# A change to a kernel

A Trainium2 kernel in raw Bass. Each change is traced through the code before it is run; then its result is given, and at the end why.

## The inputs

From the reference program:

~~~python
kernel_name = 'mk_adaln_attn_ffn_d1_seqx_r8_1b65b6'
~~~

The reference program's inputs, by name, type and shape:

~~~text
x: float32 [4, 256, 128]
cond_1024: float32 [4, 128]
L0_cond_w_q: float32 [128, 128]
L0_cond_b_q: float32 [128]
L0_cond_w_k: float32 [128, 128]
L0_cond_b_k: float32 [128]
L0_cond_w_v: float32 [128, 128]
L0_cond_b_v: float32 [128]
L0_cond_w_o: float32 [128, 128]
L0_cond_b_o: float32 [128]
L0_cond_w_f1: float32 [128, 512]
L0_cond_b_f1: float32 [512]
L0_cond_w_f2: float32 [512, 128]
L0_cond_b_f2: float32 [128]
L0_cond_w_ada: float32 [128, 768]
L0_cond_b_ada: float32 [768]
L0_attn_W_dq: float32 [128, 32]
L0_attn_W_uq: float32 [32, 128]
L0_attn_W_dkv: float32 [128, 32]
L0_attn_W_uk: float32 [32, 128]
L0_attn_W_uv: float32 [32, 128]
L0_attn_W_o: float32 [128, 128]
L0_cond2_Wx: float32 [128, 512]
L0_cond2_Wh: float32 [128, 512]
L0_cond2_b: float32 [512]
L0_ffn_w1: float32 [128, 512]
L0_ffn_b1: float32 [512]
L0_ffn_w2: float32 [512, 128]
L0_ffn_b2: float32 [128]
~~~

## The kernel

This version passes the check below. Parts that the changes do not touch are left out, as marked.

~~~python
import math
from contextlib import ExitStack
import concourse.bass as bass
from concourse import mybir
ALU = mybir.AluOpType
ACT = mybir.ActivationFunctionType
AX = mybir.AxisListType
F32 = mybir.dt.float32
F16 = mybir.dt.float16
BF16 = mybir.dt.bfloat16
B, S, D, H = 4, 256, 128, 16
HD = D // H
FF = 512
P = 128
HALVES = S // P
TILES = B * HALVES
GROUP = 4
NG = H // GROUP
FC = FF // P
VP = 32
LN_EXP = "natural_log_exp_and_others"
TANH_EXP = "exp_and_others"
EPS = 1e-7
MAX_TANH_ARG = 1.0 - 1e-5
CLIP = math.atanh(0.9999899864196777)
LN_EPS = 1e-6
TINY = EPS * EPS
SERIES_TO = 0.25
def _beta(a, b):
    return math.exp(math.lgamma(a) + math.lgamma(b) - math.lgamma(a + b))
HEADS_UP = _beta(HD / 2, 0.5) / _beta(D / 2, 0.5)
SCALE = 1.0 / math.sqrt(HD)
MASKED = -1e30
STEPS = 32
CHUNKS = S // STEPS
GW = 4 * B
H_SCALE = 4096.0
W_SCALE = 16.0
A_SCALE = H_SCALE * W_SCALE
def adaln_attention_lstm_ffn(nc, x, cond, w_q, b_q, w_k, b_k, w_v, b_v, w_o, b_o, w_f1, b_f1, w_f2, b_f2,
                             w_ada, b_ada, W_dq, W_uq, W_dkv, W_uk, W_uv, W_o, Wx, Wh, b_g, w1, b1, w2, b2, out):
    with ExitStack() as ctx:
        def sb(name, shape, dt=F32):
            return ctx.enter_context(nc.sbuf_tensor(name, shape, dt))
        def ps(name, shape, dt=F32):
            return ctx.enter_context(nc.psum_tensor(name, shape, dt))
        def sem(name):
            return ctx.enter_context(nc.semaphore(name))
        ident = sb("ident", [P, P])
        identb = sb("identb", [P, P], BF16)
        mask0 = sb("mask0", [P, GROUP, P], BF16)
        mask1 = sb("mask1", [P, 2, S], BF16)
        ones = sb("ones", [1, P])
        cond4 = sb("cond4", [B, D])
        condT = sb("condT", [P, B])
        condB = sb("condB", [P, B, P])
        ada_w = sb("ada_w", [P, 6 * D])
        ada_b = sb("ada_b", [1, 6 * D])
        ada = sb("ada", [P, B, 6, D])
        wqkv = sb("wqkv", [P, 3, D])
# ... lines 61 to 73 left out
        bg = sb("bg", [1, 4, D])
        wha = sb("wha", [P, 4, D], F16)
        whb = sb("whb", [P, 4, D], F16)
        w1s = sb("w1s", [P, FF])
        b1s = sb("b1s", [P, FC])
# ... lines 79 to 84 left out
        v_tm = sb("v_tm", [P, TILES, D])
        x1_tm = sb("x1_tm", [P, TILES, D])
        o_tm = sb("o_tm", [P, TILES, D])
        vT = sb("vT", [P, TILES, P])
        q_tm = sb("q_tm", [P, 3, TILES, H, HD])
        q_sq = sb("q_sq", [P, 3, TILES, H, HD])
        qT = sb("qT", [P, TILES, P])
        kT = sb("kT", [P, TILES, P])
        qz = sb("qz", [P, H, B * S])
        vaug = sb("vaug", [P, TILES, H, VP])
        hn = sb("hn", [P, 3, TILES, H])
        pT = sb("pT", [P, 2, GROUP * S])
        p_mla = pT[:].rearrange("p a (c n) -> p (a c) n", n=512)
        oTs = sb("oTs", [P, 2, S])
        rd = sb("rd", [P, 2, HALVES, GROUP])
        rdm = sb("rdm", [P, 2, GROUP])
        sm = sb("sm", [P, 24, TILES])
        nq = sb("nq", [P, 3, 3 * TILES])
        hn_x = tb[:].rearrange("p t n -> p (t n)")[:, 0:3 * TILES * H]
        hn_t = tb[:].rearrange("p t n -> p (t n)")[:, 512:512 + 3 * TILES * H]
        cT = q_sq[:].rearrange("p a t h d -> p (a t h d)")[0:64, 0:B * S]
        mx = sb("mx", [P, 2, GROUP])
        pt_mla = q_sq[:].rearrange("p a t h d -> p (a t h d)")[:, 1024:2048].rearrange("p (a n) -> p a n", a=2)
        gates = sb("gates", [P, 2, 5 * B])
        so = sb("so", [P, 2, B])
        pr = sb("pr", [P, 2, 2 * B])
        th = sb("th", [P, 2, B])
        ha = sb("ha", [P, 2, B], F16)
        hb = sb("hb", [P, 2, B], F16)
        h0 = sb("h0", [P, B])
        hist = v_tm[:].rearrange("p t n -> p (t n)").rearrange("p (t b) -> p t b", b=B)
# ... lines 116 to 119 left out
        bank = ps("bank", [P, 8, 512])
# ... lines 121 to 126 left out
        ld_xtb = sem("ld_xtb")
        consts = sem("consts")
        zeros = sem("zeros")
        dve = sem("dve_chain")
        act_ch = sem("act_chain")
# ... lines 132 to 137 left out
        roots_out = sem("roots_out")
        ratio_ready = sem("ratio_ready")
        ln_ready = sem("ln_ready")
        v_ready = sem("v_ready")
        v_turned = sem("v_turned")
        vT_ready = sem("vT_ready")
        qkv_mm = sem("qkv_mm")
        qkv_ready = sem("qkv_ready")
        qk_scaled = sem("qk_scaled")
        q_turned = sem("q_turned")
        qT_ready = sem("qT_ready")
        k_turned = sem("k_turned")
        kT_ready = sem("kT_ready")
        qz_group = [sem(f"qz_group{g}") for g in range(NG)]
        vaug_ready = sem("vaug_ready")
        score_mm = sem("score_mm")
        exp_done = sem("exp_done")
        pv_mm = sem("pv_mm")
        o_copied = sem("o_copied")
# ... lines 157 to 199 left out
        th_act = sem("th_act")
        p_ready = sem("p_ready")
        so_ready = sem("so_ready")
        ff_mm = sem("ff_mm")
        gel_ready = sem("gel_ready")
        y_mm = sem("y_mm")
        y_ready = sem("y_ready")
        stored = [sem("stored_even"), sem("stored_odd")]
        block = ctx.enter_context(nc.Block())
        x_tiles = x.rearrange("b (h p) d -> p (b h) d", p=P)
        x_steps = x.rearrange("b (c t) d -> b t c d", t=STEPS)
        out_steps = out.rearrange("b (c t) d -> c t b d", t=STEPS)
        def row(a):
            return a.rearrange("(a n) -> a n", a=1)
        def spread(a):
            return row(a).partition_broadcast(P).rearrange("p a n -> p (a n)") if len(row(a).partition_broadcast(P).shape) == 3 else row(a).partition_broadcast(P)
        def column(a, c):
            return a.rearrange("(c p) -> p c", c=c)
        def flat(a):
            return a.rearrange("p t n -> p (t n)")
        UNITS = [(0, g, b, 0) for g in range(NG) for b in range(B)]
        UNITS += [(1, g, b, i) for g in range(NG) for b in range(B) for i in range(2)]
        GROUPS = [(half, g, b) for half in range(HALVES) for g in range(NG) for b in range(B)]
        FIRST_UNITS = B * NG
        SECOND_UNITS = 2 * B * NG
        TAIL_FROM = 3 * SECOND_UNITS + 6
        FFN_FROM = S // 2
        FFN_EVERY = 16
        def group_of(m):
            return m if m < FIRST_UNITS else FIRST_UNITS + (m - FIRST_UNITS) // 2
        def last_unit(g):
            return g if g < FIRST_UNITS else FIRST_UNITS + 2 * (g - FIRST_UNITS) + 1
        def blocks(m):
            half, g, b, i = UNITS[m]
            if half == 0:
                return [(GROUP * g + j, j, 0) for j in range(GROUP)]
            return [(GROUP * g + 2 * i + j, 2 * i + j, kc) for j in range(2) for kc in range(2)]
        def f1_slot(f, k):
            base = (q_tm if f < 3 else q_sq)
            v = base[:].rearrange("p a t h d -> p (a t h d)")
            o = (f % 3) * B * S + 512 * k + (FF if f == 3 else 0)
            return v[:, o:o + 512]
        @block.sync
        def _(sp):
            sp.dma_start(cond4[:], cond).then_inc(ld_ada, 16)
            sp.dma_start(ada_w[:], w_ada).then_inc(ld_ada, 16)
            sp.dma_start(ada_b[:], row(b_ada)).then_inc(ld_ada, 16)
            sp.dma_start(wqkv[:, 0, :], w_q).then_inc(ld_qkv, 16)
            sp.dma_start(wqkv[:, 1, :], w_k).then_inc(ld_qkv, 16)
            sp.dma_start(wqkv[:, 2, :], w_v).then_inc(ld_qkv, 16)
            sp.dma_start(bqkv[:, 0, :], spread(b_q)).then_inc(ld_qkv, 16)
            sp.dma_start(bqkv[:, 1, :], spread(b_k)).then_inc(ld_qkv, 16)
            sp.dma_start(bqkv[:, 2, :], spread(b_v)).then_inc(ld_qkv, 16)
            sp.dma_start(wo_c[:], w_o).then_inc(ld_cff, 16)
            sp.dma_start(bo_c[:], spread(b_o)).then_inc(ld_cff, 16)
            sp.dma_start(wf1[:], w_f1).then_inc(ld_cff, 16)
            sp.dma_start(bf1_row[:], row(b_f1)).then_inc(ld_cff, 16)
            sp.dma_start(bf1_col[:], column(b_f1, FC), allow_slow_non_contiguous=True).then_inc(ld_cff, 16)
            sp.dma_start(wf2[:], w_f2.rearrange("(c p) d -> p c d", p=P)).then_inc(ld_cff, 16)
            sp.dma_start(bf2[:], spread(b_f2)).then_inc(ld_cff, 16)
            sp.dma_start(wd[:, 0, :], W_dq).then_inc(ld_mla, 16)
            sp.dma_start(wd[:, 1, :], W_dkv).then_inc(ld_mla, 16)
            sp.dma_start(wu[0:32, 0, :], W_uq).then_inc(ld_mla, 16)
            sp.dma_start(wu[32:64, 0, :], W_uk).then_inc(ld_mla, 16)
            sp.dma_start(wu[32:64, 1, :], W_uv).then_inc(ld_mla, 16)
            sp.dma_start(wo_m[:], W_o).then_inc(ld_mla, 16)
            for w_s, w_d in ((wx, Wx), (wh, Wh)):
                src = w_d.rearrange("k (g n) -> k g n", g=4)
                sp.dma_start(w_s[:, 0, :], src[:, 2, :]).then_inc(ld_rnn, 16)
                sp.dma_start(w_s[:, 1:3, :], src[:, 0:2, :]).then_inc(ld_rnn, 16)
                sp.dma_start(w_s[:, 3, :], src[:, 3, :]).then_inc(ld_rnn, 16)
            bsrc = row(b_g).rearrange("a (g n) -> a g n", g=4)
            sp.dma_start(bg[:, 0, :], bsrc[:, 2, :]).then_inc(ld_rnn, 16)
            sp.dma_start(bg[:, 1:3, :], bsrc[:, 0:2, :]).then_inc(ld_rnn, 16)
            sp.dma_start(bg[:, 3, :], bsrc[:, 3, :]).then_inc(ld_rnn, 16)
            sp.dma_start(w1s[:], w1).then_inc(ld_rnn, 16)
            sp.dma_start(b1s[:], column(b1, FC), allow_slow_non_contiguous=True).then_inc(ld_rnn, 16)
            sp.dma_start(w2s[:], w2.rearrange("(c p) d -> p c d", p=P)).then_inc(ld_rnn, 16)
            sp.dma_start(b2s[:], row(b2)).then_inc(ld_rnn, 16)
            for bb in range(B):
                sp.dma_start(x_tb[bb:P:B, :, :], x_steps[bb]).then_inc(ld_xtb, 16)
            sp.wait_ge(zeros, 2)
            sp.wait_ge(qT_ready, 2)
            for h in range(H):
                sp.dma_start(qz[h * HD:(h + 1) * HD, h, :], flat(qT[h * HD:(h + 1) * HD])).then_inc(qz_group[h // GROUP], 16)
            sp.wait_ge(mq_ready, 2)
            sp.wait_ge(score_mm, 2 * B * NG)
            for h in range(H):
                sp.dma_start(qz[h * HD:(h + 1) * HD, h, :], flat(qT[h * HD:(h + 1) * HD])).then_inc(qz_group[h // GROUP], 16)
            for c in range(CHUNKS):
                sp.wait_ge(y_ready, c + 1)
                sp.dma_start(out_steps[c], o_sb[:, c % 2, :]).then_inc(stored[c % 2], 16)
            for k in range(2):
                sp.wait_ge(stored[k], 8 * CHUNKS)
        @block.gpsimd
        def _(pool):
            nc.gpsimd.memset(ident[:], 0.0).then_inc(consts, 1)
            nc.gpsimd.memset(mask0[:], 0.0).then_inc(consts, 1)
            nc.gpsimd.memset(mask1[:], 0.0).then_inc(consts, 1)
            nc.gpsimd.memset(ones[:], 1.0).then_inc(consts, 1)
            pool.wait_ge(consts, 4)
            nc.gpsimd.affine_select(out=ident[:], in_=ident[:], compare_op=ALU.not_equal, fill=1.0, base=0,
                                    pattern=[[-1, P]], channel_multiplier=1).then_inc(consts, 1)
            nc.gpsimd.affine_select(out=mask0[:], in_=mask0[:], compare_op=ALU.is_ge, fill=MASKED, base=0,
                                    pattern=[[0, GROUP], [-1, P]], channel_multiplier=1).then_inc(consts, 1)
            nc.gpsimd.affine_select(out=mask1[:], in_=mask1[:], compare_op=ALU.is_ge, fill=MASKED, base=P,
                                    pattern=[[0, 2], [-1, S]], channel_multiplier=1).then_inc(consts, 1)
            pool.wait_ge(consts, 7)
            nc.gpsimd.tensor_copy(identb[:], ident[:]).then_inc(consts, 1)
            nc.gpsimd.memset(vaug[:], 0.0).then_inc(zeros, 1)
            nc.gpsimd.memset(qz[:], 0.0).then_inc(zeros, 1)
        @block.scalar
        def _(act):
            act.dma_start(x_tm[:], x_tiles).then_inc(ld_x, 16)
            taken = [0, 0]
            def col(k):
                return sm[:, k, :]
            def root(a, y):
                taken[0] += 1
                act.wait_ge(roots_in, taken[0])
                nc.scalar.activation(y, a, ACT.Ln).then_inc(act_ch, 1)
                taken[1] += 1
                act.wait_ge(act_ch, taken[1])
                nc.scalar.activation(y, y, ACT.Exp, scale=-0.5).then_inc(roots_out, 1)
            def front_roots(k):
                root(col(4), col(21))
                act.wait_ge(ratio_ready, k)
                nc.scalar.activation(col(7), col(6), ACT.Ln).then_inc(ln_ready, 1)
                root(col(4), col(21))
            def join_roots(k):
                root(col(23), col(11))
                root(col(23), col(15))
                nc.scalar.preload_act_table_set(TANH_EXP)
                act.wait_ge(tanh_in, k)
                nc.scalar.activation(col(14), col(12), ACT.Tanh).then_inc(tanh_out, 1)
            nc.scalar.preload_act_table_set(LN_EXP)
            front_roots(1)
            for bb in range(B):
                act.wait_ge(ada_mm, bb + 1)
                nc.scalar.activation(ada[:, bb].rearrange("p s d -> p (s d)"),
                                     bank[:, 2 * bb:2 * bb + 2, :].rearrange("p k n -> p (k n)")[:, 0:6 * D], ACT.Copy).then_inc(ada_ready, 1)
            root(col(23), col(10))
            for k in range(2):
                act.wait_ge(v_turned, k + 1)
                nc.scalar.activation(vT[:, 4 * k:4 * k + 4, :].rearrange("p t n -> p (t n)"), bank[:, k, :], ACT.Copy).then_inc(vT_ready, 1)
            act.wait_ge(qkv_ready, TILES)
            nc.scalar.activation(q_sq[:].rearrange("p a t h d -> p (a t h d)"),
                                 q_tm[:].rearrange("p a t h d -> p (a t h d)"), ACT.Square).then_inc(squares, 1)
            root(nq[:, 1, :], nq[:, 0, :])
            root(hn_x, hn[:].rearrange("p a t h -> p (a t h)"))
            for k in range(2):
                act.wait_ge(q_turned, k + 1)
                nc.scalar.activation(qT[:, 4 * k:4 * k + 4, :].rearrange("p t n -> p (t n)"), bank[:, k, :], ACT.Copy).then_inc(qT_ready, 1)
            act.wait_ge(ld_rnn, 16 * 13)
            for w in (wx, bg):
                for g0, g1, f in ((0, 3, .5), (3, 4, 1.)):
                    nc.scalar.mul(w[:, g0:g1, :], w[:, g0:g1, :], A_SCALE * f).then_inc(w_ready, 1)
            for g0, g1, f in ((0, 3, .5), (3, 4, 1.)):
                nc.scalar.mul(wh[:, g0:g1, :], wh[:, g0:g1, :], W_SCALE * f).then_inc(w_ready, 1)
            act.wait_ge(w_ready, 6)
            nc.scalar.activation(wha[:].rearrange("p g n -> p (g n)"), wh[:].rearrange("p g n -> p (g n)"), ACT.Copy).then_inc(w_ready, 1)
            nc.scalar.mul(h0[:], condT[:], H_SCALE).then_inc(w_ready, 1)
            for w in range(2 * B * NG):
                act.wait_ge(score_mm, w + 1)
                if w >= 2:
                    act.wait_ge(pv_mm, w - 1)
                pair = w % 2
                nc.scalar.activation(pT[:, pair, :], bank[:, 2 * pair:2 * pair + 2, :].rearrange("p k n -> p (k n)"),
                                     ACT.Exp, scale=SCALE).then_inc(exp_done, 1)
            for k in range(2):
                act.wait_ge(oT_mm, k + 1)
                nc.scalar.activation(vT[:, 4 * k:4 * k + 4, :].rearrange("p t n -> p (t n)"), bank[:, k, :], ACT.Copy).then_inc(oT_ready, 1)
            join_roots(1)
            nc.scalar.preload_act_table_set(LN_EXP)
            front_roots(2)
            root(col(23), col(10))
            for k in range(2):
                act.wait_ge(v_turned, 3 + k)
                nc.scalar.activation(vT[:, 4 * k:4 * k + 4, :].rearrange("p t n -> p (t n)"), bank[:, k, :], ACT.Copy).then_inc(vT_ready, 1)
            for t in range(TILES):
                act.wait_ge(f1n_mm, t + 1)
                nc.scalar.activation(q_sq[:].rearrange("p a t h d -> p (a t h d)")[:, 0:FF], bank[:, 4 + t % 2, :], ACT.Square,
                                     accum_out=sm[:, 20, t:t + 1]).then_inc(f1_norm, 1)
                act.wait_ge(f1_norm, t + 1)
            root(col(23), col(20))
            join_roots(2)
            for k in range(2):
                act.wait_ge(co_turned, k + 1)
                nc.scalar.activation(vT[:, 4 * k:4 * k + 4, :].rearrange("p t n -> p (t n)"), bank[:, k, :], ACT.Copy).then_inc(co_ready, 1)
            for k in range(2):
                act.wait_ge(c_mm, k + 1)
                nc.scalar.activation(cT[:, 512 * k:512 * k + 512], bank[0:64, 2 + k, :], ACT.Copy).then_inc(c_ready, 1)
            for k in range(2):
                act.wait_ge(u_mm, k + 1)
                nc.scalar.mul(flat(qT[:, 4 * k:4 * k + 4, :]), bank[:, k, :], SCALE).then_inc(mq_ready, 1)
            def m_exp(m):
                act.wait_ge(mx_ready, m + 1)
                if m >= 2:
                    act.wait_ge(mt_mm, m - 1)
                n = P * (UNITS[m][0] + 1)
                for j in range(512 // n):
                    ins = nc.scalar.activation(p_mla[:, m % 2, j * n:(j + 1) * n], bank[:, m % 2, j * n:(j + 1) * n],
                                               ACT.Exp, bias=mx[:, m % 2, j:j + 1])
                ins.then_inc(mp_ready, 1)
            for m in range(FIRST_UNITS):
                m_exp(m)
            def gelu(c):
                act.wait_ge(ff_mm, c + 1)
                if c >= 2:
                    act.wait_ge(y_mm, c - 1)
                for f in range(FC):
                    ins = nc.scalar.activation(gel[:, c % 2, f, :], bank[:, c % 2, f * P:(f + 1) * P], ACT.Gelu,
                                               scale=1.0 / H_SCALE, bias=b1s[:, f:f + 1])
                ins.then_inc(gel_ready, 1)
            def act_jobs(t):
                m, w = divmod(t, 3)
                if w == 0 and 1 <= m <= SECOND_UNITS:
                    yield lambda: m_exp(FIRST_UNITS + m - 1)
                if t >= FFN_FROM and (t - FFN_FROM) % FFN_EVERY == 3 and (t - FFN_FROM) // FFN_EVERY < CHUNKS - 1:
                    yield lambda: gelu((t - FFN_FROM) // FFN_EVERY)
            for t in range(S):
                k = t % 2
                src = bank[:, 6 + (t // STEPS) % 2, (t % STEPS) * GW:(t % STEPS + 1) * GW]
                if t == 0:
                    act.wait_ge(c_new, 1)
                act.wait_ge(gates_mm, t + 1)
                nc.scalar.activation(gates[:, k, 0:GW], src, ACT.Tanh, scale=1.0 / A_SCALE).then_inc(gates_act, 1)
                act.wait_ge(c_new, t + 2)
                nc.scalar.activation(th[:, k, :], gates[:, 1 - k, 4 * B:5 * B], ACT.Tanh, scale=0.5).then_inc(th_act, 1)
                for job in act_jobs(t):
                    job()
            gelu(CHUNKS - 1)
        @block.vector
        def _(vec):
            counts = {}
            def step(ins, signal=None):
                s = dve if signal is None else signal
                ins.then_inc(s, 1)
                counts[id(s)] = counts.get(id(s), 0) + 1
                vec.wait_ge(s, counts[id(s)])
            V = nc.vector
            def wide(a):
                return a.unsqueeze(2).to_broadcast([P, TILES, D])
# ... lines 443 to 448 left out
            def col(k):
                return sm[:, k, :]
            def rsqrt(a, y, t):
                vec.wait_ge(roots_out, counts[id(roots_in)])
                step(V.tensor_tensor(t, y, y, ALU.mult))
                step(V.scalar_tensor_tensor(t, t, -0.5, a, ALU.mult, ALU.mult))
                step(V.scalar_tensor_tensor(y, t, 1.5, y, ALU.add, ALU.mult))
            def front(src, part):
# ... lines 457 to 496 left out
                step(V.tensor_scalar(col(10), col(10), CLIP, 1.0, ALU.mult, ALU.min))
            def join(src, part, dst, signal):
                step(V.tensor_tensor(tb[:], ta[:], ta[:], ALU.mult))
                step(V.tensor_reduce(col(11), tb[:], AX.X, ALU.add))
# ... lines 501 to 535 left out
            for t in range(TILES):
                vec.wait_ge(qkv_mm, t + 1)
                V.scalar_tensor_tensor(q_tm[:, :, t].rearrange("p a h d -> p a (h d)"),
                                       bank[:, 2 + t % 4, 0:3 * D].rearrange("p (a n) -> p a n", a=3), sm[:, 10, t:t + 1],
                                       bqkv[:], ALU.mult, ALU.add).then_inc(qkv_ready, 1)
            vec.wait_ge(squares, 1)
            hn_f = hn[:].rearrange("p a t h -> p (a t) h")
            hn_g = hn[:].rearrange("p a t h -> p (a t h)")
            q_f = q_tm[:].rearrange("p a t h d -> p (a t h) d")
            step(V.tensor_reduce(hn_g, q_sq[:].rearrange("p a t h d -> p (a t h) d"), AX.X, ALU.add))
            step(V.tensor_reduce(nq[:, 0, :], hn_f, AX.X, ALU.add))
            step(V.tensor_scalar(nq[:, 1, :], nq[:, 0, :], TINY, None, ALU.max), roots_in)
            rsqrt(nq[:, 1, :], nq[:, 0, :], nq[:, 2, :])
            step(V.tensor_scalar(nq[:, 0, :], nq[:, 0, :], CLIP, 1.0, ALU.mult, ALU.min))
            step(V.tensor_scalar(nq[:, 0, :], nq[:, 0, :], HEADS_UP, None, ALU.mult))
            step(V.tensor_scalar(hn_x, hn_g, TINY, None, ALU.max), roots_in)
            rsqrt(hn_x, hn_g, hn_t)
            step(V.tensor_scalar(hn_g, hn_g, CLIP, None, ALU.mult))
            step(V.tensor_tensor(hn_f, hn_f, nq[:, 0, :].unsqueeze(2).to_broadcast([P, 3 * TILES, H]), ALU.min))
            n = 2 * TILES * H
            step(V.tensor_tensor(q_f[:, 0:n, :], q_f[:, 0:n, :], hn_g[:, 0:n].unsqueeze(2).to_broadcast([P, n, HD]), ALU.mult), qk_scaled)
            vec.wait_ge(zeros, 2)
            step(V.tensor_tensor(vaug[:].rearrange("p t h v -> p (t h) v")[:, :, 0:HD], q_f[:, n:n + TILES * H, :],
                                 hn_g[:, n:n + TILES * H].unsqueeze(2).to_broadcast([P, TILES * H, HD]), ALU.mult))
            step(V.memset(vaug[:, :, :, HD:HD + 1], HEADS_UP), vaug_ready)
            vec.wait_ge(w_ready, 8)
            step(V.tensor_tensor(whb[:], wh[:], wha[:], ALU.subtract), h_ready)
            for k in range(2):
                vec.wait_ge(k_turned, k + 1)
                V.tensor_copy(flat(kT[:, 4 * k:4 * k + 4, :]), bank[:, 2 + k, :]).then_inc(kT_ready, 1)
            def o_copy(u):
                vec.wait_ge(pv_mm, 2 * u + 2)
                if u >= 2:
                    vec.wait_ge(o_turned, u - 1)
                V.tensor_copy(oTs[:, u % 2, :], bank[:, 4 + u % 2, 0:S]).then_inc(o_copied, 1)
            def o_norm(u):
                vec.wait_ge(o_turned, u + 1)
                g, bb = divmod(u, B)
                tr = bank[:, 6 + u % 2, 0:S].rearrange("p (h j v) -> p h j v", h=HALVES, j=GROUP)
                step(V.reciprocal(rd[:, u % 2], tr[:, :, :, HD]))
                o4 = o_tm[:].rearrange("p t (g j d) -> p t g j d", g=NG, d=HD)
                V.tensor_tensor(o4[:, HALVES * bb:HALVES * bb + HALVES, g], tr[:, :, :, 0:HD],
                                rd[:, u % 2].unsqueeze(3).to_broadcast([P, HALVES, GROUP, HD]), ALU.mult).then_inc(o_normed, 1)
            for u in range(B * NG):
                o_copy(u)
                if u:
                    o_norm(u - 1)
            o_norm(B * NG - 1)
            vec.wait_ge(ld_cff, 16 * 7)
            vec.wait_ge(attn_mm, 1)
            step(V.tensor_tensor(ta[:], bank[:, 2:4, :].rearrange("p k (t n) -> p (k t) n", n=D),
                                 bo_c[:].unsqueeze(1).to_broadcast([P, TILES, D]), ALU.add))
            join(x_tm, 2, x1_tm, dve)
            front(x1_tm, 3)
# ... lines 590 to 605 left out
            for k in range(2):
                vec.wait_ge(u_mm, 3 + k)
                V.tensor_copy(flat(kT[:, 4 * k:4 * k + 4, :]), bank[:, 2 + k, :]).then_inc(mk_ready, 1)
            for k in range(2):
                vec.wait_ge(mv_mm, k + 1)
                V.tensor_copy(vaug[:, 4 * k:4 * k + 4, :, 0:HD], bank[:, 4 + k, :].rearrange("p (t h d) -> p t h d", t=4, h=H)).then_inc(mv_ready, 1)
            def m_max(m):
                half = UNITS[m][0]
                n = P * (half + 1)
                vec.wait_ge(ms_mm, m + 1)
                if m >= 2:
                    vec.wait_ge(mp_ready, m - 1)
                V.tensor_reduce(mx[:, m % 2, 0:512 // n], bank[:, m % 2, :].rearrange("p (j n) -> p j n", n=n), AX.X, ALU.max,
                                negate=True).then_inc(mx_ready, 1)
            def m_weights(m):
                vec.wait_ge(mt_mm, m + 1)
                if m >= 2:
                    vec.wait_ge(mpv_mm, m - 1)
                V.tensor_copy(pt_mla[:, m % 2, :], bank[:, 2 + m % 2, :]).then_inc(mt_ready, 1)
            def m_out(g):
                vec.wait_ge(mpv_mm, last_unit(g) + 1)
                if g >= 2:
                    vec.wait_ge(mo_turned, g - 1)
                V.tensor_copy(oTs[:, g % 2, 0:P], bank[:, 4, 0:P]).then_inc(mo_copied, 1)
            def m_norm(g):
                half, hg, b = GROUPS[g]
                vec.wait_ge(mo_turned, g + 1)
                tr = bank[:, 5, 0:P].rearrange("p (j v) -> p j v", j=GROUP)
                step(V.reciprocal(rdm[:, g % 2], tr[:, :, HD]))
                o4 = o_tm[:].rearrange("p t (g j d) -> p t g j d", g=NG, d=HD)
                V.tensor_tensor(o4[:, HALVES * b + half, hg], tr[:, :, 0:HD],
                                rdm[:, g % 2].unsqueeze(2).to_broadcast([P, GROUP, HD]), ALU.mult).then_inc(mo_normed, 1)
            def m_oT(half):
                vec.wait_ge(moT_mm, half + 1)
                V.tensor_copy(oT[:, half * 512:half * 512 + 512].rearrange("p (t b) -> p t b", b=B),
                              bank[:, 0, :].rearrange("p (b t) -> p t b", b=B)).then_inc(moT_ready, 1)
            def m_x1(half):
                vec.wait_ge(x1_mm, half + 1)
                V.tensor_copy(x1T[:, half * 512:half * 512 + 512], bank[:, 1, :]).then_inc(x1_ready, 1)
# ... lines 645 to 659 left out
            def result(c):
                vec.wait_ge(y_mm, c + 1)
                vec.wait_ge(ld_xtb, 64)
                if c >= 2:
                    vec.wait_ge(stored[c % 2], 16 * (c // 2))
                V.tensor_tensor(o_sb[:, c % 2, :], bank[:, 2 + c % 2, 0:D], x_tb[:, c, :], ALU.add).then_inc(y_ready, 1)
            def vec_jobs(t):
# ... lines 667 to 677 left out
                if t == TAIL_FROM + 10:
                    yield lambda: m_x1(1)
                if t >= FFN_FROM and (t - FFN_FROM) % FFN_EVERY == 12 and (t - FFN_FROM) // FFN_EVERY < CHUNKS - 1:
                    yield lambda: result((t - FFN_FROM) // FFN_EVERY)
            for t in range(S):
                k = t % 2
# ... lines 684 to 691 left out
                V.tensor_tensor(hs, so[:, k, :], th[:, k, :], ALU.mult).then_inc(hist_ready, 1)
                vec.wait_ge(hist_ready, t + 1)
                V.tensor_tensor(hb[:, k, :], hs, ha[:, k, :], ALU.subtract).then_inc(hb_ready, 1)
                for job in vec_jobs(t):
                    job()
            result(CHUNKS - 1)
        @block.tensor
        def _(pe):
            T = nc.tensor
            pe.wait_ge(consts, 8)
            pe.wait_ge(ld_ada, 48)
            T.transpose(bank[:, 0, 0:B], cond4[:], ident[0:B, 0:B]).then_inc(cond_t, 1)
            pe.wait_ge(cond_bc, 1)
            pe.wait_ge(dve, 2)
            for bb in range(B):
                for k, (a, z) in enumerate(((0, 512), (512, 6 * D))):
                    T.matmul(bank[:, 2 * bb + k, 0:z - a], condB[:, bb, :], ada_w[:, a:z], start=True, stop=False)
                    ins = T.matmul(bank[:, 2 * bb + k, 0:z - a], ones[:], ada_b[:, a:z], start=False, stop=True)
                ins.then_inc(ada_mm, 1)
            def turn8(src, base, signal):
                for k in range(2):
                    for t in range(4):
                        ins = T.transpose(bank[:, base + k, t * P:(t + 1) * P], src(4 * k + t), ident[:])
                    ins.then_inc(signal, 1)
            pe.wait_ge(v_ready, 1)
            pe.wait_ge(ada_ready, B)
            turn8(lambda t: v_tm[:, t, :], 0, v_turned)
            pe.wait_ge(ld_qkv, 96)
            for t in range(TILES):
                pe.wait_ge(vT_ready, 1 + t // 4)
                if t >= 4:
                    pe.wait_ge(qkv_ready, t - 3)
                T.matmul(bank[:, 2 + t % 4, 0:3 * D], vT[:, t, :], wqkv[:].rearrange("p a n -> p (a n)"), start=True, stop=True).then_inc(qkv_mm, 1)
            pe.wait_ge(qk_scaled, 1)
            turn8(lambda t: q_tm[:, 0, t].rearrange("p h d -> p (h d)"), 0, q_turned)
            turn8(lambda t: q_tm[:, 1, t].rearrange("p h d -> p (h d)"), 2, k_turned)
            def scores(w):
                u, kc = divmod(w, 2)
                g, bb = divmod(u, B)
                if w >= 2:
                    pe.wait_ge(exp_done, w - 1)
                for j in range(2):
                    h = GROUP * g + 2 * j
                    ins = T.matmul(bank[:, 2 * (w % 2) + j, :], kT[:, HALVES * bb + kc, :], qz[:, h:h + 2, bb * S:(bb + 1) * S],
                                   start=True, stop=True)
                ins.then_inc(score_mm, 1)
            def values(w):
                u, kc = divmod(w, 2)
                g, bb = divmod(u, B)
                pe.wait_ge(exp_done, w + 1)
                if kc == 0 and u >= 2:
                    pe.wait_ge(o_copied, u - 1)
                for j in range(GROUP):
                    ins = T.matmul(bank[VP * j:VP * j + VP, 4 + u % 2, 0:S], vaug[:, HALVES * bb + kc, GROUP * g + j, :],
                                   pT[:, w % 2, j * S:(j + 1) * S], start=(kc == 0), stop=(kc == 1), tile_position=(0, VP * j))
                ins.then_inc(pv_mm, 1)
            def o_turn(u):
                pe.wait_ge(o_copied, u + 1)
                if u >= 2:
                    pe.wait_ge(o_normed, u - 1)
                for half in range(HALVES):
                    ins = T.transpose(bank[:, 6 + u % 2, half * P:(half + 1) * P], oTs[:, u % 2, half * P:(half + 1) * P], ident[:])
                ins.then_inc(o_turned, 1)
            pe.wait_ge(qT_ready, 2)
            pe.wait_ge(kT_ready, 2)
            pe.wait_ge(qz_group[0], 16 * GROUP)
            pe.wait_ge(vaug_ready, 1)
            N = 2 * B * NG
            scores(0)
            for w in range(N):
                if w + 1 < N:
                    if (w + 1) % (2 * B) == 0:
                        pe.wait_ge(qz_group[(w + 1) // (2 * B)], 16 * GROUP)
                    scores(w + 1)
                values(w)
                if w % 2 == 0 and w >= 2:
                    o_turn(w // 2 - 1)
            o_turn(B * NG - 1)
            pe.wait_ge(o_normed, B * NG)
            turn8(lambda t: o_tm[:, t, :], 0, oT_mm)
            pe.wait_ge(ld_cff, 16 * 7)
            for t in range(TILES):
                pe.wait_ge(oT_ready, 1 + t // 4)
                ins = T.matmul(bank[:, 2 + t // 4, (t % 4) * P:(t % 4 + 1) * P], vT[:, t, :], wo_c[:], start=True, stop=True)
            ins.then_inc(attn_mm, 1)
            pe.wait_ge(v_ready, 2)
            turn8(lambda t: v_tm[:, t, :], 0, v_turned)
            pe.wait_ge(vT_ready, 4)
            for f in range(FC):
                for k in range(2):
# ... lines 782 to 784 left out
                    T.matmul(bank[:, 2 + i % 2, :], wf1[:, f * P:(f + 1) * P], vT[:, 4 * k:4 * k + 4, :].rearrange("p t n -> p (t n)"),
                             start=True, stop=True).then_inc(f1_mm, 1)
                    t = i
                    if t >= 2:
                        pe.wait_ge(f1_norm, t - 1)
                    T.matmul(bank[:, 4 + t % 2, :], vT[:, t, :], wf1[:], start=True, stop=False)
                    T.matmul(bank[:, 4 + t % 2, :], ones[:], bf1_row[:], start=False, stop=True).then_inc(f1n_mm, 1)
            pe.wait_ge(f1_ready, 2 * FC)
            for t in range(TILES):
# ... lines 794 to 800 left out
            for k in range(2):
                pe.wait_ge(co_ready, k + 1)
                T.matmul(bank[0:64, 2 + k, :], wd[:].rearrange("p a n -> p (a n)"), flat(vT[:, 4 * k:4 * k + 4, :]),
                         start=True, stop=True).then_inc(c_mm, 1)
            pe.wait_ge(c_ready, 2)
            for j in range(2):
                for k in range(2):
                    T.matmul(bank[:, 2 * j + k, :], wu[32 * j:32 * j + 32, 0, :], cT[32 * j:32 * j + 32, 512 * k:512 * k + 512],
                             start=True, stop=True).then_inc(u_mm, 1)
            for k in range(2):
                for t in range(4):
# ... lines 812 to 815 left out
            def m_scores(m, part=None):
                half, g, b, i = UNITS[m]
                n = P * (half + 1)
                per = 512 // n
                if part in (None, 0):
                    if m >= 2:
                        pe.wait_ge(mp_ready, m - 1)
                    T.matmul(bank[:, m % 2, :], identb[:], (mask0, mask1)[half][:], start=True, stop=True)
                js = range(per) if part is None else [part]
                for j in js:
                    h = GROUP * g + 2 * i + j
                    ins = T.matmul(bank[:, m % 2, j * n:(j + 1) * n], qz[:, h, b * S + half * P:b * S + half * P + P],
                                   kT_flat[:, b * S:b * S + n], start=False, stop=True, skip_group_check=True)
                if js[-1] == per - 1:
                    ins.then_inc(ms_mm, 1)
            def m_turn(m):
                pe.wait_ge(mp_ready, m + 1)
                if m >= 2:
                    pe.wait_ge(mt_ready, m - 1)
                for i in range(4):
                    ins = T.transpose(bank[:, 2 + m % 2, i * P:(i + 1) * P], p_mla[:, m % 2, i * P:(i + 1) * P], ident[:])
                ins.then_inc(mt_mm, 1)
            def m_values(m):
                half, _, b, _ = UNITS[m]
                g = group_of(m)
                pe.wait_ge(mt_ready, m + 1)
                if g >= 1:
                    pe.wait_ge(mo_copied, g)
                for i, (h, j, kc) in enumerate(blocks(m)):
                    ins = T.matmul(bank[VP * j:VP * j + VP, 4, 0:P], vaug[:, HALVES * b + kc, h, :], pt_mla[:, m % 2, i * P:(i + 1) * P],
                                   start=(kc == 0), stop=(kc == half), tile_position=(0, VP * j))
                ins.then_inc(mpv_mm, 1)
            def m_back(g):
                pe.wait_ge(mo_copied, g + 1)
                if g >= 1:
                    pe.wait_ge(mo_normed, g)
                T.transpose(bank[:, 5, 0:P], oTs[:, g % 2, 0:P], ident[:]).then_inc(mo_turned, 1)
            def m_turn_out(half):
                pe.wait_ge(mo_normed, (half + 1) * FIRST_UNITS)
                for b in range(B):
                    ins = T.transpose(bank[:, 0, b * P:(b + 1) * P], o_tm[:, HALVES * b + half, :], ident[:])
                ins.then_inc(moT_mm, 1)
            def m_x1(half, c):
                if c == 0:
                    pe.wait_ge(moT_ready, half + 1)
                i = half * 4 + c
                T.matmul(bank[:, 1, c * P:(c + 1) * P], wo_m[:], oT[:, i * P:(i + 1) * P], start=True, stop=False)
                ins = T.matmul(bank[:, 1, c * P:(c + 1) * P], x_tb[:, i, :], ident[:], start=False, stop=True)
                if c == 3:
                    ins.then_inc(x1_mm, 1)
            pe.wait_ge(mv_ready, 2)
            pe.wait_ge(mq_ready, 2)
            pe.wait_ge(mk_ready, 2)
            pe.wait_ge(qz_group[0], 16 * 2 * GROUP)
            m_scores(0)
            for m in range(FIRST_UNITS):
                if m + 1 < FIRST_UNITS:
                    if (m + 1) % B == 0:
                        pe.wait_ge(qz_group[(m + 1) // B], 16 * 2 * GROUP)
                    m_scores(m + 1)
                if m >= 1:
                    m_values(m - 1)
                m_turn(m)
                if m >= 2:
                    m_back(m - 2)
            m_values(FIRST_UNITS - 1)
            m_back(FIRST_UNITS - 2)
            m_back(FIRST_UNITS - 1)
# ... lines 884 to 889 left out
            def inputs_of(c, g):
                acc = bank[:, 6 + c % 2, :].rearrange("p (t g b) -> p t g b", g=4, b=B)
                if g == 0 and c == 4:
                    pe.wait_ge(x1_ready, 2)
                T.matmul(acc[:, :, g, :], bg[:, g, :], ones[:].rearrange("a (t b) -> a t b", b=B), start=(g == 0), stop=True,
                         skip_group_check=True)
                T.matmul(acc[:, :, g, :], wx[:, g, :], x1T[:, c * P:(c + 1) * P], start=False, stop=True, skip_group_check=True)
            def ffn_up(c, fs=range(FC)):
                pe.wait_ge(hist_ready, STEPS * (c + 1))
                if c >= 2:
                    pe.wait_ge(gel_ready, c - 1)
                for f in fs:
                    ins = T.matmul(bank[:, c % 2, f * P:(f + 1) * P], w1s[:, f * P:(f + 1) * P],
                                   hist[:, c * STEPS:(c + 1) * STEPS, :].rearrange("p t b -> p (t b)"), start=True, stop=True)
                if fs[-1] == FC - 1:
                    ins.then_inc(ff_mm, 1)
            def ffn_down(c, part=(0, 1, 2)):
                pe.wait_ge(gel_ready, c + 1)
                if c >= 2:
                    pe.wait_ge(y_ready, c - 1)
                y = bank[:, 2 + c % 2, 0:D]
                if 0 in part:
                    T.matmul(y, ones[:], b2s[:], start=True, stop=False)
                    T.matmul(y, oT[:, c * P:(c + 1) * P], wo_m[:], start=False, stop=False)
                for f in (f for p in part if p for f in (2 * p - 2, 2 * p - 1)):
                    ins = T.matmul(y, gel[:, c % 2, f, :], w2s[:, f, :], start=False, stop=(f == FC - 1))
                if 2 in part:
                    ins.then_inc(y_mm, 1)
# ... lines 918 to 947 left out
                def add(w, h):
                    for g in range(4):
                        ins = T.matmul(acc[:, g * B:(g + 1) * B], w[:, g, :], h, start=False, stop=True, skip_group_check=True)
                    return ins
# ... lines 952 to 962 left out
_INS = ['x', 'cond_1024', 'L0_cond_w_q', 'L0_cond_b_q', 'L0_cond_w_k', 'L0_cond_b_k', 'L0_cond_w_v', 'L0_cond_b_v',
# ... lines 964 to 966 left out
def kernel(**inputs):
# ... lines 968 to 972 left out
    for name in _INS:
        a = np.ascontiguousarray(inputs[name])
        arrays[f"in_{name}"] = a
        args.append(nc.dram_tensor(f"in_{name}", a.shape, mybir.dt.from_np(a.dtype), kind="ExternalInput").ap())
    args.append(nc.dram_tensor("out_y", (B, S, D), F32, kind="ExternalOutput").ap())
# ... lines 978 to 981 left out
~~~

## The check

Each version is built for the chip and then run in the instruction-level simulator with its race detector on. The run must end, and the outputs must be finite and agree with the reference within bounds. A version can fail by a data race, a semaphore race, a deadlock, NaN or inf, wrong values, a read of memory that it has not written, or a refusal by the build. The simulator fills memory that was never written with NaN and refuses most reads of bytes that still belong to an earlier tile. The race detector takes semaphore waits and drains, with what follows from them, as order. Queue order serves between TensorE's matmuls and transposes, except in the row-tile case below; on another engine it does not order a compute instruction's write after an earlier compute instruction's read, whatever the distance. It also counts as data races, when nothing orders them, two engines on one PSUM bank and 32-partition quadrant, reads included; two matmuls from different row tiles of one tiling mode into one bank and quadrant; and two Pool instructions in which different Q7 cores both read or both write the same 16 partitions, the cores being counted from each operand's start partition. A wait on an engine's compute instruction covers its earlier compute instructions. Most reads of SBUF or PSUM bytes last written under another tensor's name are refused, padding included.

## Change 1, to the kernel above

~~~diff
--- before.py
+++ after.py
@@ -31,6 +31,8 @@
 HEADS_UP = _beta(HD / 2, 0.5) / _beta(D / 2, 0.5)
 SCALE = 1.0 / math.sqrt(HD)
 MASKED = -1e30
+QK_SCALE = 1024.0
+SLOTS = 4
 STEPS = 32
 CHUNKS = S // STEPS
 GW = 4 * B
@@ -48,6 +50,7 @@
             return ctx.enter_context(nc.semaphore(name))
         ident = sb("ident", [P, P])
         identb = sb("identb", [P, P], BF16)
+        identh = sb("identh", [P, P], F16)
         mask0 = sb("mask0", [P, GROUP, P], BF16)
         mask1 = sb("mask1", [P, 2, S], BF16)
         ones = sb("ones", [1, P])
@@ -91,6 +94,10 @@
         qT = sb("qT", [P, TILES, P])
         kT = sb("kT", [P, TILES, P])
         qz = sb("qz", [P, H, B * S])
+        pairs = qz[:].rearrange("p h n -> p (h n)").bitcast(F16)
+        kS, qS = (pairs[:, i * NG * B * S:(i + 1) * NG * B * S].rearrange("p (g n) -> p g n", g=NG) for i in range(2))
+        k_pair, q_pair = (pairs[:, i * TILES * H * SLOTS * HD:(i + 1) * TILES * H * SLOTS * HD].rearrange(
+            "p (t h s d) -> p (t h) s d", t=TILES, s=SLOTS, d=HD) for i in range(2, 4))
         vaug = sb("vaug", [P, TILES, H, VP])
         hn = sb("hn", [P, 3, TILES, H])
         pT = sb("pT", [P, 2, GROUP * S])
@@ -144,6 +151,10 @@
         qkv_mm = sem("qkv_mm")
         qkv_ready = sem("qkv_ready")
         qk_scaled = sem("qk_scaled")
+        k_high = sem("k_high")
+        q_high = sem("q_high")
+        k_low = sem("k_low")
+        q_low = sem("q_low")
         q_turned = sem("q_turned")
         qT_ready = sem("qT_ready")
         k_turned = sem("k_turned")
@@ -206,6 +217,9 @@
         y_ready = sem("y_ready")
         stored = [sem("stored_even"), sem("stored_odd")]
         block = ctx.enter_context(nc.Block())
+        qk_f = q_tm[:].rearrange("p a t h d -> p (a t h) d")
+        def doubled(a):
+            return a.unsqueeze(2).to_broadcast([P, TILES * H, 2, HD])
         x_tiles = x.rearrange("b (h p) d -> p (b h) d", p=P)
         x_steps = x.rearrange("b (c t) d -> b t c d", t=STEPS)
         out_steps = out.rearrange("b (c t) d -> c t b d", t=STEPS)
@@ -279,11 +293,7 @@
             for bb in range(B):
                 sp.dma_start(x_tb[bb:P:B, :, :], x_steps[bb]).then_inc(ld_xtb, 16)
             sp.wait_ge(zeros, 2)
-            sp.wait_ge(qT_ready, 2)
-            for h in range(H):
-                sp.dma_start(qz[h * HD:(h + 1) * HD, h, :], flat(qT[h * HD:(h + 1) * HD])).then_inc(qz_group[h // GROUP], 16)
             sp.wait_ge(mq_ready, 2)
-            sp.wait_ge(score_mm, 2 * B * NG)
             for h in range(H):
                 sp.dma_start(qz[h * HD:(h + 1) * HD, h, :], flat(qT[h * HD:(h + 1) * HD])).then_inc(qz_group[h // GROUP], 16)
             for c in range(CHUNKS):
@@ -306,7 +316,9 @@
                                     pattern=[[0, 2], [-1, S]], channel_multiplier=1).then_inc(consts, 1)
             pool.wait_ge(consts, 7)
             nc.gpsimd.tensor_copy(identb[:], ident[:]).then_inc(consts, 1)
+            nc.gpsimd.tensor_copy(identh[:], ident[:]).then_inc(consts, 1)
             nc.gpsimd.memset(vaug[:], 0.0).then_inc(zeros, 1)
+            pool.wait_ge(score_mm, 2 * B * NG)
             nc.gpsimd.memset(qz[:], 0.0).then_inc(zeros, 1)
         @block.scalar
         def _(act):
@@ -347,9 +359,13 @@
                                  q_tm[:].rearrange("p a t h d -> p (a t h d)"), ACT.Square).then_inc(squares, 1)
             root(nq[:, 1, :], nq[:, 0, :])
             root(hn_x, hn[:].rearrange("p a t h -> p (a t h)"))
-            for k in range(2):
-                act.wait_ge(q_turned, k + 1)
-                nc.scalar.activation(qT[:, 4 * k:4 * k + 4, :].rearrange("p t n -> p (t n)"), bank[:, k, :], ACT.Copy).then_inc(qT_ready, 1)
+            act.wait_ge(qk_scaled, 1)
+            nc.scalar.activation(k_pair[:, :, 0:SLOTS:2, :], doubled(qk_f[:, TILES * H:2 * TILES * H, :]), ACT.Copy).then_inc(k_high, 1)
+            act.wait_ge(qk_scaled, 2)
+            nc.scalar.activation(q_pair[:, :, 0:2, :], doubled(qk_f[:, 0:TILES * H, :]), ACT.Copy).then_inc(q_high, 1)
+            for g in range(NG):
+                act.wait_ge(q_turned, g + 1)
+                nc.scalar.activation(qS[:, g, :], bank[:, NG + g, :].bitcast(F16), ACT.Copy).then_inc(qT_ready, 1)
             act.wait_ge(ld_rnn, 16 * 13)
             for w in (wx, bg):
                 for g0, g1, f in ((0, 3, .5), (3, 4, 1.)):
@@ -365,7 +381,7 @@
                     act.wait_ge(pv_mm, w - 1)
                 pair = w % 2
                 nc.scalar.activation(pT[:, pair, :], bank[:, 2 * pair:2 * pair + 2, :].rearrange("p k n -> p (k n)"),
-                                     ACT.Exp, scale=SCALE).then_inc(exp_done, 1)
+                                     ACT.Exp, scale=SCALE / QK_SCALE ** 2).then_inc(exp_done, 1)
             for k in range(2):
                 act.wait_ge(oT_mm, k + 1)
                 nc.scalar.activation(vT[:, 4 * k:4 * k + 4, :].rearrange("p t n -> p (t n)"), bank[:, k, :], ACT.Copy).then_inc(oT_ready, 1)
@@ -552,17 +568,24 @@
             rsqrt(hn_x, hn_g, hn_t)
             step(V.tensor_scalar(hn_g, hn_g, CLIP, None, ALU.mult))
             step(V.tensor_tensor(hn_f, hn_f, nq[:, 0, :].unsqueeze(2).to_broadcast([P, 3 * TILES, H]), ALU.min))
-            n = 2 * TILES * H
-            step(V.tensor_tensor(q_f[:, 0:n, :], q_f[:, 0:n, :], hn_g[:, 0:n].unsqueeze(2).to_broadcast([P, n, HD]), ALU.mult), qk_scaled)
-            vec.wait_ge(zeros, 2)
-            step(V.tensor_tensor(vaug[:].rearrange("p t h v -> p (t h) v")[:, :, 0:HD], q_f[:, n:n + TILES * H, :],
-                                 hn_g[:, n:n + TILES * H].unsqueeze(2).to_broadcast([P, TILES * H, HD]), ALU.mult))
+            n = TILES * H
+            for a in (1, 0):
+                V.scalar_tensor_tensor(q_f[:, a * n:a * n + n, :], q_f[:, a * n:a * n + n, :], QK_SCALE,
+                                       hn_g[:, a * n:a * n + n].unsqueeze(2).to_broadcast([P, n, HD]), ALU.mult, ALU.mult).then_inc(qk_scaled, 1)
+            vec.wait_ge(qk_scaled, 2)
+            vec.wait_ge(k_high, 1)
+            V.tensor_tensor(k_pair[:, :, 1:SLOTS:2, :], doubled(q_f[:, n:2 * n, :]), k_pair[:, :, 0:SLOTS:2, :], ALU.subtract).then_inc(k_low, 1)
+            vec.wait_ge(q_high, 1)
+            V.tensor_tensor(q_pair[:, :, 2:SLOTS, :], doubled(q_f[:, 0:n, :]), q_pair[:, :, 0:2, :], ALU.subtract).then_inc(q_low, 1)
+            vec.wait_ge(zeros, 1)
+            step(V.tensor_tensor(vaug[:].rearrange("p t h v -> p (t h) v")[:, :, 0:HD], q_f[:, 2 * n:3 * n, :],
+                                 hn_g[:, 2 * n:3 * n].unsqueeze(2).to_broadcast([P, TILES * H, HD]), ALU.mult))
             step(V.memset(vaug[:, :, :, HD:HD + 1], HEADS_UP), vaug_ready)
             vec.wait_ge(w_ready, 8)
             step(V.tensor_tensor(whb[:], wh[:], wha[:], ALU.subtract), h_ready)
-            for k in range(2):
-                vec.wait_ge(k_turned, k + 1)
-                V.tensor_copy(flat(kT[:, 4 * k:4 * k + 4, :]), bank[:, 2 + k, :]).then_inc(kT_ready, 1)
+            for g in range(NG):
+                vec.wait_ge(k_turned, g + 1)
+                V.tensor_copy(kS[:, g, :], bank[:, g, :].bitcast(F16)).then_inc(kT_ready, 1)
             def o_copy(u):
                 vec.wait_ge(pv_mm, 2 * u + 2)
                 if u >= 2:
@@ -698,7 +721,7 @@
         @block.tensor
         def _(pe):
             T = nc.tensor
-            pe.wait_ge(consts, 8)
+            pe.wait_ge(consts, 9)
             pe.wait_ge(ld_ada, 48)
             T.transpose(bank[:, 0, 0:B], cond4[:], ident[0:B, 0:B]).then_inc(cond_t, 1)
             pe.wait_ge(cond_bc, 1)
@@ -722,18 +745,22 @@
                 if t >= 4:
                     pe.wait_ge(qkv_ready, t - 3)
                 T.matmul(bank[:, 2 + t % 4, 0:3 * D], vT[:, t, :], wqkv[:].rearrange("p a n -> p (a n)"), start=True, stop=True).then_inc(qkv_mm, 1)
-            pe.wait_ge(qk_scaled, 1)
-            turn8(lambda t: q_tm[:, 0, t].rearrange("p h d -> p (h d)"), 0, q_turned)
-            turn8(lambda t: q_tm[:, 1, t].rearrange("p h d -> p (h d)"), 2, k_turned)
+            for pair, low, base, signal in ((k_pair, k_low, 0, k_turned), (q_pair, q_low, NG, q_turned)):
+                pe.wait_ge(low, 1)
+                stacks = pair.rearrange("p (t g j) s d -> p t g (j s d)", t=TILES, g=NG)
+                for g in range(NG):
+                    for t in range(TILES):
+                        ins = T.transpose(bank[:, base + g, :].bitcast(F16)[:, t * P:(t + 1) * P], stacks[:, t, g], identh[:])
+                    ins.then_inc(signal, 1)
             def scores(w):
                 u, kc = divmod(w, 2)
                 g, bb = divmod(u, B)
                 if w >= 2:
                     pe.wait_ge(exp_done, w - 1)
-                for j in range(2):
-                    h = GROUP * g + 2 * j
-                    ins = T.matmul(bank[:, 2 * (w % 2) + j, :], kT[:, HALVES * bb + kc, :], qz[:, h:h + 2, bb * S:(bb + 1) * S],
-                                   start=True, stop=True)
+                for j in range(GROUP):
+                    rows = slice(SLOTS * HD * j, SLOTS * HD * (j + 1))
+                    ins = T.matmul(bank[:, 2 * (w % 2) + j // 2, (j % 2) * S:(j % 2 + 1) * S], kS[rows, g, bb * S + kc * P:bb * S + (kc + 1) * P],
+                                   qS[rows, g, bb * S:(bb + 1) * S], start=True, stop=True, tile_position=(SLOTS * HD * j, 0))
                 ins.then_inc(score_mm, 1)
             def values(w):
                 u, kc = divmod(w, 2)
@@ -752,16 +779,13 @@
                 for half in range(HALVES):
                     ins = T.transpose(bank[:, 6 + u % 2, half * P:(half + 1) * P], oTs[:, u % 2, half * P:(half + 1) * P], ident[:])
                 ins.then_inc(o_turned, 1)
-            pe.wait_ge(qT_ready, 2)
-            pe.wait_ge(kT_ready, 2)
-            pe.wait_ge(qz_group[0], 16 * GROUP)
+            pe.wait_ge(qT_ready, NG)
+            pe.wait_ge(kT_ready, NG)
             pe.wait_ge(vaug_ready, 1)
             N = 2 * B * NG
             scores(0)
             for w in range(N):
                 if w + 1 < N:
-                    if (w + 1) % (2 * B) == 0:
-                        pe.wait_ge(qz_group[(w + 1) // (2 * B)], 16 * GROUP)
                     scores(w + 1)
                 values(w)
                 if w % 2 == 0 and w >= 2:
@@ -866,12 +890,12 @@
             pe.wait_ge(mv_ready, 2)
             pe.wait_ge(mq_ready, 2)
             pe.wait_ge(mk_ready, 2)
-            pe.wait_ge(qz_group[0], 16 * 2 * GROUP)
+            pe.wait_ge(qz_group[0], 16 * GROUP)
             m_scores(0)
             for m in range(FIRST_UNITS):
                 if m + 1 < FIRST_UNITS:
                     if (m + 1) % B == 0:
-                        pe.wait_ge(qz_group[(m + 1) // B], 16 * 2 * GROUP)
+                        pe.wait_ge(qz_group[(m + 1) // B], 16 * GROUP)
                     m_scores(m + 1)
                 if m >= 1:
                     m_values(m - 1)
~~~

### Trace

1. Hunks in order.
- Constants QK_SCALE = 1024 and SLOTS = 4; new SBUF `identh` [128,128] F16.
- `pairs`: F16 view of `qz`, cut into `kS`, `qS`, `k_pair`, `q_pair`.
- Semaphores k_high, q_high, k_low, q_low; helpers `qk_f` and `doubled`.
- sync: the first 16 `qz` DMAs and the `score_mm` wait are removed.
- gpsimd: `identh` copy (consts reaches 9); `memset(qz)` moved behind `score_mm` 32.
- scalar: writes the high halves, copies four q banks (4 to 7) to `qS`; Exp scale divided by 1024 squared.
- vector: scales k then q, writes the low halves, copies banks 0 to 3 to `kS`.
- tensor: 64 F16 transposes; `scores` becomes four matmuls with `tile_position=(32*j, 0)`; `qz_group` counts halve.

2. Do the views fit? `qz` holds 16*1024 = 16384 fp32 per partition, 32768 F16 elements. `kS` is 0 to 4095 and `qS` 4096 to 8191 (NG*B*S = 4096). `k_pair` and `q_pair` each take 8*16*4*8 = 4096, at i = 2 and 3, so 8192 to 16383. They are disjoint, in bounds, and all belong to the tensor `qz`. `identh` adds 256 bytes per partition; the full total cannot be formed from the printed lines.

3. Is every byte of the pairs written before its first read? Scalar writes `k_pair[:, :, 0:SLOTS:2, :]`, slots 0 and 2, after `qk_scaled` 1. The vector loop runs a = 1 first, so count 1 means k is scaled. Vector waits `qk_scaled` 2 and `k_high` 1, then writes slots 1 and 3, and signals k_low. For q, scalar writes slots 0 and 1, vector slots 2 and 3, behind `q_high`. PE waits on `low`, which follows the high wait, so all four slots are filled and ordered. Shapes are [128,128,2,8] on both sides, with inputs at partition 0. The in-place scaling of q_tm follows `squares`, so the Square read is done.

4. Is the arithmetic right? k slots are high, low, high, low; q slots high, high, low, low. The 32-row dot product gives (kh+kl)(qh+ql), scaled by 1024 twice, and Exp divides by `QK_SCALE ** 2`. The softmax scale is kept. F16 overflows at an unscaled value near 64; the CLIP bound on norms, about 6, keeps entries below that. No value fault shows.

5. Transposes. `stacks[:, t, g]` flattens j, s, d with steps 32, 8, 1, giving 128 contiguous columns. Output is 128 F16 elements at t*128; t = 7 ends at 1024 F16 = 2 KiB, exactly one bank. The Trainium skill says that a 2-byte transpose writes pairs as 4-byte words and is right for unit step with even, aligned runs; 128 elements starting at a multiple of 256 bytes satisfy this. `identh` is finished: PE waits consts 9. So head j of group g lands at partitions 32j to 32j+31 of bank `base + g`.

6. Bank conflicts in the transposes. k writes banks 0 to 3: the scalar reads of 0 and 1 ended before `vT_ready` 2, which PE waited on, and vector reads of 2 to 5 precede `k_low` through the vector wait on `qk_scaled` 2. q writes banks 4 to 7; banks 6 and 7 were last read by scalar under `ada_ready`. While PE fills bank 5, scalar reads bank 4, after `q_turned` 1. Separate banks; closed by `act.wait_ge(q_turned, g + 1)`. Vector copies k banks under `k_turned` g+1 likewise.

7. Can the queues lock? Scalar needs `q_turned`, PE needs `q_low`, vector needs `q_high`, scalar gives that before waiting on `q_turned`. Vector then waits `zeros` 1, given by the vaug memset before Pool's new wait. Vector waits `w_ready` 8, which scalar gives after the `qS` copies, none of which depend on `kT_ready`. Vector then copies `kS`; PE waits `kT_ready` 4. No cycle. Pool waits for `score_mm` 32, which PE can reach, and has no later work another queue needs except `zeros` 2, used by sync before the second-stage DMAs.

8. Is `memset(qz)` ordered after all uses of the pairs? `score_mm` 32 is on the last score matmul, behind `qT_ready` 4 and `kT_ready` 4. Matmuls complete in order, so the reads of kS and qS are finished, and the earlier copies and transposes too. Then sync waits `zeros` 2 and `mq_ready` 2 and fills each head block once: 4 heads * 16 = 64 per group, agreeing with `16 * GROUP`.

9. Now `scores(0)`: u = 0, kc = 0, g = 0. The old form was two full 128-row matmuls, one per bank. The new one:
- j = 0: rows 0 to 31, bank 0, columns 0 to 255, tile (0,0).
- j = 1: rows 32 to 63, bank 0 (`j // 2` = 0), columns 256 to 511, tile (32,0).
- j = 2: rows 64 to 95, bank 1, columns 0 to 255.
- j = 3: rows 96 to 127, bank 1, columns 256 to 511.
Each stationary slice is [32,128], so every output covers 128 partitions, all four quadrants. Are j = 0 and j = 1 separated by anything? The only semaphore in the function is `exp_done` before the loop and `score_mm` after it; no wait stands between the matmuls. They are different row tiles, same tiling mode, writing one bank and the same quadrants.

10. Does queue order or disjoint columns save this? The Trainium skill states that different row tiles may not access one PSUM bank at once and that software must keep them apart; its measurements report a collision from two row tiles in one bank and quadrant. The rule is by bank and quadrant, not by address, so column halves do not help. The check likewise excepts row tiles from queue order. At w = 1, j = 0 and 1 share bank 2; at w = 31, again banks 2 and 3. The pairing recurs in all 32 trips. For contrast, the later `wu` matmuls at rows 0 and 32 use bank `2 * j + k`, distinct per row tile.

11. Remaining places. `values` uses column tiles in different quadrants, unchanged, and waits `exp_done`. Exp reads banks 2*pair and 2*pair+1 after `score_mm`, and reuse waits `exp_done` w-1. `qT` is now first written by the MLA copies, and sync reads it after `mq_ready` 2. The left-out lines in front, join, pe_jobs, vec_jobs and kernel do not bear on step 9.

12. Weighing: dataflow, counts and numerics hold. One fault stands, on every schedule: two row-tile matmuls in one bank and quadrant with nothing between them, met first in `scores(0)`. The forecast is a data race on PSUM bank 0.

Verdict before the run: it fails with a data race (chance of passing: 4 in 100).

### Result

The version failed with a data race.

~~~text
PsumBankConflict: PSUM bank conflict (core 0): PE WRITE(bank) and the earlier PE WRITE(bank) both use PSUM bank 0, partitions 0-31, and nothing orders them: the earlier instruction is PE instruction #98 and engine PE is only synchronized with PE instructions through #97. PSUM collision: two Tensor Engine matmuls from different row tiles (stationary operands at SBUF partitions 0 and 32, tiling mode 32x128) write the same PSUM bank quadrant (partitions 0-127 and 0-127) without ordering. The PE array runs different row tiles of one tiling mode concurrently; on trn2 this is NRT error 1004 (PSUM_COLLISION) at 4 or more fp32 columns per matmul and silently wrong sums at 1-2 columns.
Prior Instruction I-5497 :  PE Matmult wait:S[vaug_ready]>=1 out=[dt.float32@bank_set:[[4096, 128], [1, 256]]] in=[dt.float16@qz_set+4096:[[32768, 32], [1, 256]], dt.float16@qz_set:[[32768, 32], [1, 128]]] start_tensor_calc=True stop_tensor_calc=True tile_size=(32, 128) tile_position=(0, 0) 
Current Instruction I-5498 :  PE Matmult out=[dt.float32@bank_set+256:[[4096, 128], [1, 256]]] in=[dt.float16@qz_set+1052672:[[32768, 32], [1, 256]], dt.float16@qz_set+1048576:[[32768, 32], [1, 128]]] start_tensor_calc=True stop_tensor_calc=True tile_size=(32, 128) tile_position=(32, 0) 
~~~

## Trying a fix

Steps 9 and 10 found this fault: instruction I-5497 at `tile_position=(0, 0)` and I-5498 at `(32, 0)` are j = 0 and j = 1 of `scores(0)`, both in bank 0. Heads 2 and 3 repeat it in bank 1; each pair needs a completion wait.

~~~diff
--- before.py
+++ after.py
@@ -163,4 +163,5 @@
         vaug_ready = sem("vaug_ready")
         score_mm = sem("score_mm")
+        score_half = sem("score_half")
         exp_done = sem("exp_done")
         pv_mm = sem("pv_mm")
@@ -758,8 +759,12 @@
                 if w >= 2:
                     pe.wait_ge(exp_done, w - 1)
-                for j in range(GROUP):
+                for j in (0, 2, 1, 3):
+                    if j == 1:
+                        pe.wait_ge(score_half, w + 1)
                     rows = slice(SLOTS * HD * j, SLOTS * HD * (j + 1))
                     ins = T.matmul(bank[:, 2 * (w % 2) + j // 2, (j % 2) * S:(j % 2 + 1) * S], kS[rows, g, bb * S + kc * P:bb * S + (kc + 1) * P],
                                    qS[rows, g, bb * S:(bb + 1) * S], start=True, stop=True, tile_position=(SLOTS * HD * j, 0))
+                    if j == 2:
+                        ins.then_inc(score_half, 1)
                 ins.then_inc(score_mm, 1)
             def values(w):
~~~

Heads 0 and 2 go to separate banks; the wait on head 2's increment covers both before heads 1 and 3 reuse those banks. Each trip adds one to `score_half`, matching `w + 1`, and head 3 still signals `score_mm` last. Across trips, `exp_done` orders bank reuse. The remaining risks are one more semaphore and a fault in the later `memset(qz)` or head DMAs that the first failure hid; neither looks likely. Chance of passing: 85 in 100.

The patched version passed the check.

The run confirms that the wait on `score_half` orders both pairs in all 32 trips, and no second fault showed; the patched version was not run on a chip. The patch cures the fault. It gives up some harmless overlap: head 1 also waits for head 2, which writes another bank. The F16 views and split halves stay, and no other printed place needs mending.

## Why change 1 failed

The rule goes by bank and quadrant: queue order does not separate different row tiles of one tiling mode, so two that write the same quadrant need different banks, a wait or an explicit drain. It stands in the check's text and on the Trainium skill's PSUM page. The original `scores` used full 128-row matmuls, one per bank. A chip is harmed too: that page's measurement gives error 1004 at 4 or more fp32 columns, and here there are 256.

The trace in hindsight. Steps 9 and 10 decided it, and they hold: the bank index beside the tile position for j = 0 and 1, then the row-tile exception to queue order. Step 2 left the SBUF total open, since it rests on unprinted lines; the patched version was built and ran. It keeps the F16 views, high and low halves, transposes, `qz` memset order and the 64 count of `qz_group`, so the simulator's pass supports steps 2 to 8.

To carry over. When a full-height matmul is split into row tiles with `tile_position`, list the PSUM bank and quadrants of each tile's output: different row tiles of one tiling mode that would write one bank and quadrant need different banks or quadrants, or a wait or an explicit drain between them, even where their columns are disjoint.
